# A change to a kernel

A Trainium2 kernel in raw Bass. Each change is traced through the code before it is run; then its result is given, and at the end why.

## The inputs

From the reference program:

~~~python
kernel_name = 'mk_decoder_postln_d2_seqx_r4_0fb831'
~~~

The reference program's inputs, by name, type and shape:

~~~text
x: float32 [8, 256, 256]
ctx_1024: float32 [8, 256, 256]
L0_attn_Wq: float32 [256, 256]
L0_attn_Wk: float32 [256, 256]
L0_attn_Wv: float32 [256, 256]
L0_attn_Wo: float32 [256, 256]
L0_attn_bo: float32 [256]
L0_attn_ln_g: float32 [256]
L0_attn_ln_b: float32 [256]
L0_attn_q_gamma: float32 [64]
L0_attn_k_gamma: float32 [64]
L0_xattn_wq_w: float32 [256, 1024]
L0_xattn_wq_b: float32 [1024]
L0_xattn_wk_w: float32 [256, 1024]
L0_xattn_wk_b: float32 [1024]
L0_xattn_wv_w: float32 [256, 1024]
L0_xattn_wv_b: float32 [1024]
L0_xattn_mk: float32 [1, 128, 1024]
L0_xattn_mv: float32 [1, 128, 1024]
L0_xattn_wo_w: float32 [1024, 256]
L0_xattn_wo_b: float32 [256]
L0_ffn_gamma: float32 [256]
L0_ffn_beta: float32 [256]
L0_ffn_Wr: float32 [256, 8]
L0_ffn_br: float32 [8]
L0_ffn_W1: float32 [8, 256, 1024]
L0_ffn_b1: float32 [8, 1024]
L0_ffn_W2: float32 [8, 1024, 256]
L0_ffn_b2: float32 [8, 256]
L1_attn_A_log: float32 [256, 16]
L1_attn_D: float32 [256]
L1_attn_dt_proj_w: float32 [256, 64]
L1_attn_dt_proj_b: float32 [256]
L1_attn_x_proj_w: float32 [64, 256]
L1_attn_B_proj_w: float32 [16, 256]
L1_attn_C_proj_w: float32 [16, 256]
L1_xattn_Wq: float32 [256, 256]
L1_xattn_bq: float32 [256]
L1_xattn_Wk: float32 [256, 256]
L1_xattn_bk: float32 [256]
L1_xattn_Wv: float32 [256, 256]
L1_xattn_bv: float32 [256]
L1_xattn_Wo: float32 [256, 256]
L1_xattn_bo: float32 [256]
L1_ffn_Wg: float32 [256, 8]
L1_ffn_Wu: float32 [8, 256, 512]
L1_ffn_Wd: float32 [8, 512, 256]
L1_ffn_W1: float32 [256, 512]
L1_ffn_W2: float32 [512, 256]
~~~

## The kernel

This version passes the check below. Parts that the changes do not touch are left out, as marked.

~~~python
import concourse.bass as bass
from concourse import mybir
from contextlib import ExitStack
ALU = mybir.AluOpType
ACT = mybir.ActivationFunctionType
AX = mybir.AxisListType
TOP_K = 2
SLOTS = 256
LN_EPS = 1e-5
RMS_EPS = 1e-8
SCALE = 64 ** -0.5
DT_MIN, DT_MAX = 0.001, 0.1
def attention_layers(nc, sems, x_in, ctx_in, x, empty, w):
    fp32, fp32r = mybir.dt.float32, mybir.dt.float32r
    B, S, D = x_in.shape
    HX, MEM = 16, w["mvx"].shape[0]
    P0, PX = 2, HX // 2
    ND, KD = S // 128, D // 128
    KEYS = S + MEM
    KX = KEYS // 128
    U0, UX = 4 * P0, 4 * PX
    NS = B * U0
    UNITS = NS + B * UX
    SELF_PAIRS = B * P0
    assert ND == 2 and KD == 2 and KX == 3 and U0 == 8 and UX == 32
    RING, Q_RING, V_BUFS = 8, 4, 4
    R_LAG, N_LAG, T_LAG, V_LAG, O_LAG = 3, 3, 5, 11, 12
    ctx = ExitStack()
    with ctx:
        def sb(n, shape, dt=fp32):
            return ctx.enter_context(nc.sbuf_tensor(f"a_{n}", shape, dt))
# ... lines 32 to 52 left out
        pexp = sb("pexp", [128, RING, KEYS])
        pT = sb("pT", [128, 2, 2, KX, S])
# ... lines 55 to 72 left out
        ident = sb("ident", [128, 128])
        zero = sb("zero", [1, D])
        minus_half = sb("minus_half", [128, ND])
        rms_step = sb("rms_step", [128, ND * 8])
        rms = sb("rms", [128, ND * 8])
        rms_root = sb("rms_root", [128, ND * 8])
        st = {n: sb(f"st_{n}", [128, ND, 6]) for n in ("x", "x1", "xo")}
        mv = {n: sb(f"mv_{n}", [128, ND, 2]) for n in ("x", "x1", "xo")}
        root = {n: sb(f"root_{n}", [128, ND]) for n in ("x", "x1", "xo")}
# ... lines 82 to 98 stand in the diff
        def pair_at(v, lag):
            return (v - lag) // 4 if v >= lag and (v - lag) % 4 == 0 and (v - lag) // 4 < UNITS // 4 else None
        JOBS_AT = {}
        def put(v, kind, b, part=0, parts=1):
            if 0 <= b < B:
                JOBS_AT.setdefault(v, []).append((kind, b, part, parts))
        for t in range(-3, B + 3):
            v = U0 * t
            put(v, "xnT", t + 2)
            put(v + 2, "oself", t - 2)
            put(v + 4, "qkT0", t + 1)
            put(v + 5, "qkT1", t + 1)
            put(v + 5, "vs", t + 2)
            put(v + 6, "qk0", t + 2)
            put(v + 7, "qk1", t + 2)
        for i in range(-1, B + 1):
            v = NS + UX * i
            for at, kind, b in ((0, "k6", i), (1, "k7", i), (2, "q3", i), (11, "q4", i), (16, "q5", i), (16, "ctxT", i + 1), (17, "q6", i),
                                (18, "q7", i), (19 if i >= 0 else 17, "x1T", i + 1), (19, "k0", i + 1), (20, "k1", i + 1), (21, "k2", i + 1), (22, "k3", i + 1),
                                (23, "k4", i + 1), (24, "q0", i + 1), (29, "q1", i + 1), (30, "k5", i + 1), (31, "q2", i + 1)):
                put(v + at, kind, b)
            for p in range(PX):
                put(v + 3 + p, "ox", i - 1, p, PX)
            for s in range(ND):
                for part in range(KD):
                    put(v + 12 + 2 * s + part, f"v{s}1", i, part, KD)
# ... lines 125 to 131 stand in the diff
        for v in range(FIRST, END):
            m = pair_at(v, V_LAG)
            for kind, b, part, parts in JOBS_AT.get(v, []) + ([("pv", m, 0, 1)] if m is not None else []):
                if part == 0:
                    if kind in FIXED and v <= SHARED_TO:
                        bank = FIXED[kind]
                    elif v < HELD_TO:
                        bank = 5
                    else:
                        bank = min((5, 6, 7), key=lambda n: (busy_to.get(n, FIRST) >= v, order[n]))
                    BANK[kind, b] = bank
                    BEFORE[kind, b] = last_in.get(bank)
                    last_in[bank] = (kind, b)
                    order[bank] = len(BANK)
                    busy_to[bank] = v + parts - 1
                if part == parts - 1 and kind != "pv":
                    NUMBER[kind, b] = len(NUMBER)
# ... lines 149 to 155 stand in the diff
        SPLIT_DONE = {name: n + 1 for n, (name, c, v) in enumerate(CHUNKS)}
        staged = {"wqkv": pT[:].rearrange("p a b c s -> p (a b c s)")[:, 0:KD * 3 * D].rearrange("p (k n) -> p k n", k=KD),
                  "wo0": stage[:, 0:KD * D].rearrange("p (k n) -> p k n", k=KD), "mk": stage[:].rearrange("p (k n) -> p k n", k=PX),
                  "wk": vx[:, 0:KD, :], "wv": vx[:, 0:KD, :], "wq": vx[:, 0:KD, :],
                  "wox": scratch[:, 0:PX * D].rearrange("p (k n) -> p k n", k=PX)}
        split = {"wo0": wo0, "wk": [t[:] for t in wk], "wv": [t[:] for t in wv], "wq": [t[:] for t in wq],
                 "mk": [t[:, :, S:KEYS] for t in ks], "wox": wox}
# ... lines 163 to 179 left out
        c_low = sem("c_low"); x1_low = sem("x1_low"); k_low = sem("k_low"); q_low = sem("q_low"); vx_ready = sem("vx_ready")
        scores_raw = sem("scores_raw"); maxed = sem("maxed"); exped = sem("exped"); recip = sem("recip"); normed = sem("normed")
        pt_raw = sem("pt_raw"); pt_copied = [sem("pt_copied0"), sem("pt_copied1")]
        o_raw = sem("o_raw"); o_high = sem("o_high"); o_split = sem("o_split")
        def wait_drained(eng, job):
            kind, b = job
            if kind == "pv":
                eng.wait_ge(o_split, b + 1)
            elif kind == "xnT":
                eng.wait_ge(high, HIGH[job] + 1)
            elif kind in ("qk0", "qk1"):
                eng.wait_ge(qk_normed, 2 * b + int(kind[2]) + 1)
            elif kind in ("qkT0", "qkT1"):
                eng.wait_ge(qk_low, 2 * b + int(kind[3]) + 1)
            elif kind == "vs":
                eng.wait_ge(vs_ready, b + 1)
            elif kind == "oself":
                eng.wait_ge(x1_sum, b + 1)
            elif kind == "ctxT":
                eng.wait_ge(c_low, b + 1)
            elif kind == "x1T":
                eng.wait_ge(x1_low, b + 1)
            elif kind == "ox":
                eng.wait_ge(xo_sum, b + 1)
            elif kind[0] == "k":
                eng.wait_ge(k_low, PX * b + int(kind[1]) + 1)
            elif kind[0] == "q":
                eng.wait_ge(q_low, PX * b + int(kind[1]) + 1)
            else:
                eng.wait_ge(vx_ready, 4 * b + 2 * int(kind[2]) + int(kind[1]) + 1)
        def copy_pt(eng, copy, u):
            n, m = pt_of(u), u // 4
            eng.wait_ge(pt_raw, n + 1)
            if m >= 2:
# ... lines 214 to 222 stand in the diff
                token_rows = lambda a, b: a[b].rearrange("(t p) d -> p t d", p=128)
                sp.dma_start(rows(0), token_rows(x_in, 0)).then_inc(x_loaded[0], 16)
                sp.dma_start(gb[:, 0, :], w["ln_g"]).then_inc(s_gb, 16)
                sp.dma_start(gb[:, 1, :], w["ln_b"]).then_inc(s_gb, 16)
                sp.dma_start(staged["wqkv"], w["wqkv"]).then_inc(w_loaded["wqkv"], 16)
# ... lines 228 to 254 left out
            def _(pool):
                nc.gpsimd.memset(ident[:], 0.0).then_inc(s_gc, 1)
# ... lines 257 to 261 left out
                def norm(u):
                    pool.wait_ge(recip, u // 2 + 1)
                    n, r = keys_of(u), u % RING
                    nc.gpsimd.tensor_tensor(pexp[:, r, 0:n], pexp[:, r, 0:n], rsum[:, r:r + 1].to_broadcast([128, n]), ALU.mult).then_inc(normed, 1)
# ... lines 266 to 270 left out
                def low_rows(b):
                    pool.wait_ge(high, HIGH["xnT", b] + 1)
                    nc.gpsimd.tensor_tensor(xT[1][:], xnf[:], xT[0][:], ALU.subtract).then_inc(xT_low, 1)
                def add_bias(b, bias, done):
                    nc.gpsimd.tensor_tensor(rows(b), rows(b), bias[:].unsqueeze(1).to_broadcast([128, ND, D]), ALU.add).then_inc(done, 1)
# ... lines 276 to 302 left out
            def _(act):
# ... lines 304 to 307 left out
                def drain(kind, b):
# ... lines 309 to 311 left out
                    if kind == "xnT":
# ... lines 313 to 316 left out
                        for dst in (xnf, xT[0]):
                            for k in range(KD):
                                last = nc.scalar.activation(dst[:, k, :], bank[:, k * S:(k + 1) * S], ACT.Identity, bias=gb[:, 1, k:k + 1], scale=gb[:, 0, k:k + 1])
                        last.then_inc(high, 1)
                    elif kind in ("qk0", "qk1"):
                        nc.scalar.activation(sq[:, int(kind[2]), :], bank[:], ACT.Square).then_inc(squared, 1)
                    elif kind in ("qkT0", "qkT1"):
                        for n, dst in enumerate((qself, kself)):
                            last = nc.scalar.activation(dst[0][:, b % 2, :, tok(int(kind[3]))], bank[:, 256 * n:256 * n + 256].rearrange("p (m s) -> p m s", m=P0),
                                                        ACT.Copy, scale=qkg[:, n:n + 1])
                        last.then_inc(high, 1)
                    elif kind == "vs":
                        if b >= V_BUFS:
                            act.wait_ge(o_raw, P0 * (b - V_BUFS) + P0)
                        nc.scalar.copy(vself[:, b % V_BUFS], by_nd(bank[:])).then_inc(vs_ready, 1)
                    elif kind == "ctxT":
                        nc.scalar.copy(cT[0][:], by_kd(bank[:])).then_inc(high, 1)
                    elif kind == "x1T":
                        nc.scalar.copy(xT[0][:], by_kd(bank[:])).then_inc(high, 1)
                    elif kind[0] == "k":
                        p = int(kind[1])
                        nc.scalar.activation(ks[0][:, p, 0:S], bank[:, 0:S], ACT.Identity, bias=bkx[:, p:p + 1]).then_inc(high, 1)
                    elif kind[0] == "q":
                        p = int(kind[1])
                        nc.scalar.activation(qs[0][:, p % Q_RING, :], bank[:, 0:S], ACT.Identity, bias=bqx[:, p:p + 1]).then_inc(high, 1)
                def exponentials(u):
                    n, r = keys_of(u), u % RING
# ... lines 344 to 350 stand in the diff
                    nc.scalar.activation(rms_root[:], rms[:], ACT.Ln).then_inc(rms_log, 1)
                    act.wait_ge(rms_log, b + 1)
                    nc.scalar.activation(rms_root[:], rms_root[:], ACT.Exp, scale=-0.5).then_inc(rms_guess, 1)
                def high_part(n, name, c):
                    act.wait_ge(w_loaded[name], 16)
# ... lines 356 to 359 left out
                    nc.scalar.copy(chunk_of(name, c, split[name][0]), src).then_inc(w_high, 1)
                for v in range(FIRST, END):
                    t, r = v // U0, v % U0
                    if v == FIRST + 5:
                        act.wait_ge(w_loaded["wqkv"], 16)
                        nc.scalar.copy(wqkv[0], staged["wqkv"]).then_inc(qkv_high, 1)
                    if r == 2 and 0 <= t + 1 < B:
                        take_rms(t + 1)
                    m = pair_at(v, O_LAG)
                    if m is not None:
# ... lines 370 to 377 stand in the diff
                    u = pt_at(v)
                    if u is not None and pt_of(u) % 2 == 1:
                        copy_pt(act, nc.scalar.copy, u)
                    if v in CHUNK_AT:
                        high_part(*CHUNK_AT[v])
                    if v == NS - 16:
# ... lines 384 to 386 left out
            def _(dve):
                def job(kind, b):
                    dve.wait_ge(job_raw, NUMBER[kind, b] + 1)
                    return ps[BANK[kind, b]]
                def first_reader(kind, b):
                    bank = job(kind, b)
                    if kind == "oself":
# ... lines 394 to 398 left out
                    else:
                        s, half = int(kind[1]), int(kind[2])
                        of = slice(half * 512, half * 512 + 512)
                        nc.vector.tensor_tensor(vx[:, s, of], bank[:], bvx[:, of], ALU.add).then_inc(vx_ready, 1)
                def low_part(kind, b):
                    dve.wait_ge(high, HIGH[kind, b] + 1)
                    bank = ps[BANK[kind, b]]
                    if kind in ("qkT0", "qkT1"):
                        of = tok(int(kind[3]))
# ... lines 408 to 436 left out
                def sum_squares(b, s):
                    dve.wait_ge(squared, 2 * b + s + 1)
                    nc.vector.tensor_reduce(rms[:, s * 8:s * 8 + 8], sq[:, s, :].rearrange("p (h d) -> p h d", d=64), AX.X, ALU.add).then_inc(sq_sum, 1)
# ... lines 440 to 445 left out
                    nc.vector.scalar_tensor_tensor(rms_root[:], rms_step[:], 1.5, rms_root[:], ALU.add, ALU.mult).then_inc(rms_done, 1)
                def norm_qk(b, s):
                    dve.wait_ge(rms_done, b + 1)
                    bank = ps[BANK[f"qk{s}", b]]
                    nc.vector.tensor_tensor(sq[:, s, :].rearrange("p (h d) -> p h d", d=64), bank[:].rearrange("p (h d) -> p h d", d=64),
# ... lines 451 to 460 stand in the diff
                        nc.vector.reciprocal(rsum[:, u % RING:u % RING + 2], sums[:, u % RING:u % RING + 2]).then_inc(recip, 1)
                    m = pair_at(v, O_LAG)
                    if m is not None:
                        dve.wait_ge(o_high, m + 1)
                        parts = [t_[:, m % P0, :] for t_ in oTs] if m < SELF_PAIRS else [t_[:, m % PX, :] for t_ in oT]
                        nc.vector.tensor_tensor(parts[1], ps[BANK["pv", m]][:, 0:S], parts[0], ALU.subtract).then_inc(o_split, 1)
# ... lines 467 to 475 left out
                    for kind, b in DONE_AT.get(v, []):
                        if kind[0] == "o" or kind[0:2] in ("v0", "v1"):
                            first_reader(kind, b)
                        elif kind in WITH_HIGH and kind != "xnT":
                            low_part(kind, b)
                    u = pt_at(v)
                    if u is not None and pt_of(u) % 2 == 0:
                        copy_pt(dve, nc.vector.tensor_copy, u)
                    if 0 <= t + 3 < B:
# ... lines 485 to 490 left out
                        if r == 6:
                            if b >= 1:
                                dve.wait_ge(job_raw, NUMBER["xnT", b - 1] + 1)
# ... lines 494 to 523 left out
            def _(pe):
# ... lines 525 to 532 left out
                def transposed(bank, src):
                    for k in range(KD):
                        for s in range(ND):
                            last = nc.tensor.transpose(bank[:, k * S + s * 128:k * S + s * 128 + 128], src[:, s, k * 128:k * 128 + 128], ident[:])
                    return last
                def scores(u):
                    p, s = u // 4 % (P0 if u < NS else PX), u // 2 % 2
                    n = keys_of(u)
                    if u < NS:
                        pe.wait_ge(qk_low, 2 * (u // U0) + 2)
                        q, k = [t[:, u // U0 % 2, p, :] for t in qself], [t[:, u // U0 % 2, p, :] for t in kself]
                    else:
# ... lines 545 to 556 stand in the diff
                    n = pt_of(u)
# ... lines 558 to 571 stand in the diff
                    pe.wait_ge(pt_copied[0], n // 2)
                    pe.wait_ge(pt_copied[1], n // 2)
                    if BEFORE["pv", m] is not None:
                        wait_drained(pe, BEFORE["pv", m])
                    if m < SELF_PAIRS:
                        kx, p, vals = ND, m % P0, vself[:, m // P0 % V_BUFS]
                        pe.wait_ge(vs_ready, m // P0 + 1)
                    else:
                        i, p = (m - SELF_PAIRS) // PX, m % PX
                        kx, vals = KX, vx[:]
                        pe.wait_ge(vx_ready, 4 * i + (2 if p < PX // 2 else 4))
                    for k in range(kx):
                        for h in range(2):
                            last = nc.tensor.matmul(ps[BANK["pv", m]][64 * h:64 * h + 64, 0:S], vals[:, k, p * 128 + 64 * h:p * 128 + 64 * h + 64],
                                                    pT[:, m % 2, h, k, :], start=(k == 0), stop=(k == kx - 1))
                    last.then_inc(o_raw, 1)
                def run_job(kind, b, part, parts):
                    bank = ps[BANK[kind, b]]
                    if part == 0 and BEFORE[kind, b] is not None:
                        wait_drained(pe, BEFORE[kind, b])
                    if kind == "xnT":
                        pe.wait_ge(ln_done["x"], b + 1)
                        last = transposed(bank, xn)
                    elif kind == "vs":
# ... lines 596 to 607 left out
                    elif kind == "oself":
                        pe.wait_ge(w_low, SPLIT_DONE["wo0"])
                        pe.wait_ge(o_split, P0 * b + P0)
# ... lines 611 to 618 left out
                    elif kind == "ox":
                        pe.wait_ge(o_split, SELF_PAIRS + PX * b + part + 1)
                        pe.wait_ge(w_low, SPLIT_DONE["wox"])
                        for s in range(ND):
                            last = product(bank[:, s * D:s * D + D], [(both(oT, lambda t: t[:, part, tok(s)]), both(wox, lambda t: t[:, part, :]))],
                                           start=(part == 0 and s == 0), stop=(part == PX - 1 and s == ND - 1))
# ... lines 625 to 633 left out
                    else:
                        s, half, k = int(kind[1]), int(kind[2]), part
                        pe.wait_ge(c_low, b + 1)
                        last = product(bank[:], [(both(cT, lambda t: t[:, k, tok(s)]), both(wv, lambda t: t[:, k, half * 512:half * 512 + 512]))],
                                       start=(k == 0), stop=(k == KD - 1))
                    if part == parts - 1:
                        last.then_inc(job_raw, 1)
                pe.wait_ge(s_gc, 3)
# ... lines 642 to 649 stand in the diff
                    if u is not None:
                        transpose_weights(u)
                    m = pair_at(v, V_LAG)
                    if m is not None:
                        weighted_values(m)
def moe_layer(nc, block, sems, name, x, x_out, ready, arrivals, early_loads, w_router, b_router, ln_rows, w_up, b_up, w_down, b_down, table, results, act, shared, renorm):
# ... lines 656 to 661 left out
    TILES_SHARED = T // SLOTS if shared else 0
# ... lines 663 to 668 left out
    assert 2 * DOUBLES + SINGLES == HALVES and DOUBLES >= SINGLES
    ORDER = list(range(TILES_ROUTED))
    assert TILES_SHARED % 2 == 0 and KD == 2 and FT % 4 == 0
    AHEAD = 3 if FT > 4 else 2
    X_STEP = FT - 2
    assert X_STEP > FT - 1 - AHEAD and (shared or 3 < FT - AHEAD)
# ... lines 675 to 699 left out
    RING = 4
# ... lines 701 to 703 left out
    Y_BUFS, B_BUFS = 4, 4
    assert TILES_SHARED % Y_BUFS == 0
    def rows_ready(eng):
        for of, count in ready:
            eng.wait_ge(of, count)
    ctx = ExitStack()
    with ctx:
        def sb(n, shape, dt=fp32):
            return ctx.enter_context(nc.sbuf_tensor(f"{name}_{n}", shape, dt))
# ... lines 713 to 723 left out
        ident = sb("ident", [128, 128])
# ... lines 725 to 806 left out
        ps = [ctx.enter_context(nc.psum_tensor(f"{name}_ps{n}", [128, 512], fp32)) for n in range(8)]
# ... lines 808 to 823 left out
        def low_ready(eng, n, c):
            eng.wait_ge(w_low_dve if on_dve(n, c) else w_low_pool, lows_to(n, c, on_dve(n, c)))
        def hidden_ready(eng, m):
            if m >= FIRST_SINGLE:
                eng.wait_ge(h_whole, m - FIRST_SINGLE + 1)
            else:
                eng.wait_ge(h_split, m + FT + 2)
# ... lines 831 to 856 left out
        def _(sp):
# ... lines 858 to 872 left out
            def load_weights(j):
                n, half, wb = weights_of(j)
                at = TILES_SHARED + ORDER[j - TILES_SHARED]
# ... lines 876 to 914 left out
            for of, count in last_landed:
                sp.wait_ge(of, count)
            result_rows = results[0:2 * T, :].rearrange("(p t n) d -> p t n d", t=TT, n=2)
            if arrivals is not None:
                for part, done in zip(arrived_parts, arrived_sems):
                    sp.dma_start(arrived_rows[:, part], result_rows[:, part]).then_inc(done, 16)
            else:
                for n, part in enumerate(PARTS):
                    sp.dma_start(fin[:, part], result_rows[:, part]).then_inc(s_fin[n], 16)
                for n, part in enumerate(PARTS):
# ... lines 925 to 928 left out
                    sp.dma_start(by_tile(x_out)[:, part, :], x[:, part, :]).then_inc(s_out, 16)
                sp.wait_ge(s_out, 16 * len(PARTS))
        @block.gpsimd
        def _(pool):
            rows_ready(pool)
            nc.gpsimd.memset(ident[:], 0.0).then_inc(s_ident, 1)
# ... lines 935 to 1025 left out
        def _(act_e):
# ... lines 1027 to 1030 left out
            def high_part(weights, tile, c):
# ... lines 1032 to 1040 left out
                nc.scalar.copy(chunk(c, (w1s[wb][0], w2s[wb][0])), chunk(c, arrived(n))).then_inc(w_high, 1)
# ... lines 1042 to 1046 left out
            for g in range(GROUPS):
# ... lines 1048 to 1051 left out
                for t in range(g * GROUP, (g + 1) * GROUP):
# ... lines 1053 to 1055 left out
                    nc.scalar.copy(xT_r[:, t % 2, :, :], ps_h[t % 2][:, 0:KD * 128].rearrange("p (k n) -> p k n", k=KD)).then_inc(s_ev, 1)
# ... lines 1057 to 1064 left out
            nc.scalar.activation(prob[:], prob[:], ACT.Exp).then_inc(s_exp, 1)
# ... lines 1066 to 1069 left out
            def hidden(j, ft):
                number, half, wb = weights_of(j)
                hid = ps_hid[ft % RING][:, 0:columns(j)]
                if parts_of(j) == 1:
                    if b_up is None:
                        act_e.wait_ge(h_raw, j * FT + ft + 1)
                        act_e.wait_ge(h_used, j * FT + ft + 2 + FT - RING)
                        nc.scalar.activation(hs_whole[:, ft % RING, :], hid, act).then_inc(h_whole, 1)
# ... lines 1078 to 1081 left out
                nc.scalar.activation(hid, hid, act,
                                     bias=b1[:, number % B_BUFS, ft:ft + 1] if b_up is not None else 0.0).then_inc(h_act, 1)
                if high_on_act(j, ft):
                    n = j * FT + ft
                    act_e.wait_ge(h_act, n + 1)
                    act_e.wait_ge(h_used, n + 2 + FT - RING)
                    if b_up is not None:
                        act_e.wait_ge(bias_ready, j + 1)
                        nc.scalar.activation(hs[0][:, ft % RING, 0:columns(j)], hid, ACT.Identity, bias=nb1[:, wb, ft:ft + 1]).then_inc(h_high_act, 1)
                    else:
                        nc.scalar.copy(hs[0][:, ft % RING, 0:columns(j)], hid).then_inc(h_high_act, 1)
# ... lines 1093 to 1102 left out
            def split_x_high(j):
                act_e.wait_ge(xT_raw, j + 3)
                view = ps_t[:, 0:KD * SLOTS].rearrange("p (k n) -> p k n", k=KD)
                if parts_of(j) == 2:
                    nc.scalar.copy(xT[:, j % 2, 0], view).then_inc(xT_high, 1)
                else:
                    nc.scalar.copy(xT_whole[:, j % 2], view[:, :, 0:128]).then_inc(xT_split, 1)
# ... lines 1110 to 1140 left out
        def _(dve):
# ... lines 1142 to 1282 left out
            def weights_of_slots():
                dve.wait_ge(s_weights, 1)
                nc.vector.tensor_reduce(row_w[:], ps_wt.rearrange("p v n -> p n v"), AX.X, ALU.add).then_inc(weighted, 1)
# ... lines 1286 to 1342 left out
            def split_hidden(j, ft):
                number, half, wb = weights_of(j)
                n, r, of = j * FT + ft, ft % RING, slice(0, columns(j))
                hid = ps_hid[r][:, of]
                if parts_of(j) == 1:
                    if b_up is not None:
# ... lines 1349 to 1355 left out
                        dve.wait_ge(h_used, n + 2 + FT - RING)
# ... lines 1357 to 1365 left out
                else:
                    dve.wait_ge(h_act, n + 1)
                    dve.wait_ge(h_used, n + 2 + FT - RING)
                    if b_up is not None:
                        nc.vector.tensor_scalar(hs[0][:, r, of], hid, nb1[:, wb, ft:ft + 1], None, ALU.add).then_inc(h_high, 1)
                    else:
                        nc.vector.tensor_copy(hs[0][:, r, of], hid).then_inc(h_high, 1)
                    dve.wait_ge(h_high, n + 1 - on_act)
                if b_up is not None:
                    nc.vector.scalar_tensor_tensor(hs[1][:, r, of], hid, nb1[:, wb, ft:ft + 1], hs[0][:, r, of], ALU.add, ALU.subtract).then_inc(h_split, 1)
                else:
                    nc.vector.tensor_tensor(hs[1][:, r, of], hid, hs[0][:, r, of], ALU.subtract).then_inc(h_split, 1)
# ... lines 1378 to 1451 left out
        def _(pe):
# ... lines 1453 to 1524 left out
            def up(j, ft):
                number, half, wb = weights_of(j)
                n = j * FT + ft
                of = slice(ft * 128, (ft + 1) * 128)
# ... lines 1529 to 1589 left out
def state_space_and_linear_layers(nc, block, sems, used_sems, x, arrivals, early, S, w, ctx_in, lw):
# ... lines 1591 to 1593 left out
    N = w["a_log"].shape[2]
    R = w["dt_w"].shape[0]
    W = 512
    CH, NB, TC = T // W, W // S, W // 128
    UNITS = CH * N
# ... lines 1599 to 1605 left out
    def experts_done(eng):
        for of, count in last_landed:
            eng.wait_ge(of, count)
    ctx = ExitStack()
    with ctx:
        def sb(n, shape, dt=fp32):
            return ctx.enter_context(nc.sbuf_tensor(f"s_{n}", shape, dt))
# ... lines 1613 to 1618 left out
        ident = sb("ident", [128, 128])
# ... lines 1620 to 1641 left out
        xnT = sb("xnT", [128, 2, KD, S])
# ... lines 1643 to 1668 left out
        SEQS, ND = T // S, S // 128
# ... lines 1670 to 1722 left out
        def _(pool):
            experts_done(pool)
            nc.gpsimd.memset(ident[:], 0.0).then_inc(s_gc, 1)
# ... lines 1726 to 1776 left out
            def add_bias(c, half):
                b = c * 2 + half
                pool.wait_ge(j_raw, NUMBER[f"X{half}.{c}"] + 1)
# ... lines 1780 to 1824 left out
        def _(act):
# ... lines 1826 to 1830 left out
            def columns(c, half):
                b = taken(f"T{half}.{c}")
                at = c % 2 * W + half * 256
                nc.scalar.copy(xT[:, :, at:at + 256].rearrange("p k (t s) -> p t k s", t=2),
                               b.rearrange("p (t k s) -> p t k s", t=2, k=KD)).then_inc(j_act, 1)
            def projected(c):
# ... lines 1837 to 1839 left out
                nc.scalar.copy(rbc[:, cols(c)], b).then_inc(j_act, 1)
            def softplus(c):
                act.wait_ge(j_dve, COUNT[f"D1.{c}"])
                nc.scalar.activation(delta[:, :, cols(c)], delta[:, :, cols(c)], ACT.Exp).then_inc(dt_exp, 1)
                act.wait_ge(dt_exp, c + 2)
                nc.scalar.activation(delta[:, :, cols(c)], delta[:, :, cols(c)], ACT.Ln, bias=one[:, 0:1]).then_inc(dt_soft, 1)
            def first_softplus(k):
                act.wait_ge(j_dve, COUNT[f"D{k}.0"])
                nc.scalar.activation(delta[:, k, cols(0)], delta[:, k, cols(0)], ACT.Exp).then_inc(dt_exp, 1)
                act.wait_ge(dt_exp, k + 1)
                nc.scalar.activation(delta[:, k, cols(0)], delta[:, k, cols(0)], ACT.Ln, bias=one[:, 0:1]).then_inc(dt_soft, 1)
# ... lines 1851 to 1860 left out
            def row_of_b(u):
                act.wait_ge(bc_in[u % BC_RING], 16 * (u // BC_RING) + 16)
                act.wait_ge(inp_ready, u + 1)
                nc.scalar.copy(b_ps[:], bc_rows[:, u % BC_RING, 0, :]).then_inc(b_copied, 1)
# ... lines 1865 to 1874 left out
            def columns_again(c, half):
                b = taken(f"X{half}.{c}")
                nc.scalar.copy(xnT[:, half], b.rearrange("p (k s) -> p k s", k=KD)).then_inc(j_act, 1)
# ... lines 1878 to 1882 left out
            def total(c):
                act.wait_ge(y_total, c + 1)
                nc.scalar.copy(ysum[:, c % 2, :], y_ps[:]).then_inc(y_copied, 1)
            def rows_back(c, half):
                b = taken(f"Y{half}.{c}")
                t = c * TC + half * 2
                nc.scalar.copy(x[:, t:t + 2, :], b.rearrange("p (t d) -> p t d", t=2)).then_inc(j_act, 1)
            def linear(job, b):
                p = taken(f"{job}.{b}")
                halves_of = p.rearrange("p (k s) -> p k s", k=KD)
                if job == "LcT":
                    nc.scalar.copy(cT[:], halves_of).then_inc(j_act, 1)
# ... lines 1895 to 1898 left out
                elif job == "Lv":
                    nc.scalar.copy(lv[:], halves_of).then_inc(j_act, 1)
                elif job == "LkR":
                    nc.scalar.copy(kR[:], halves_of).then_inc(j_act, 1)
# ... lines 1903 to 1906 left out
                elif job == "LM":
                    nc.scalar.copy(cwo[:], halves_of).then_inc(j_act, 1)
                elif job == "LW":
                    nc.scalar.copy(w2[:, b], halves_of).then_inc(j_act, 1)
                else:
                    nc.scalar.copy(lbias[:, b, :], p[:, 0:D]).then_inc(j_act, 1)
            def exponentials(b):
                act.wait_ge(k_maxed, b + 1)
                for m in range(KD):
                    last = nc.scalar.activation(kT[:, m, :], kT[:, m, :], ACT.Exp, bias=k_nmax[:, m:m + 1], accum_out=k_sums[:, m:m + 1])
                last.then_inc(k_exped, 1)
# ... lines 1918 to 1923 left out
            nc.scalar.activation(neg_a[:], neg_a[:], ACT.Exp).then_inc(a_exp, 1)
# ... lines 1925 to 1967 left out
            for half in range(2):
                of = slice(half * S, half * S + S)
                nc.scalar.copy(halves(ysum[:, LAST % 2, :])[:, :, of], halves(y_ps[:])[:, :, of]).then_inc(y_copied, 1)
# ... lines 1971 to 1973 left out
        def _(dve):
# ... lines 1975 to 2081 left out
            for u in range(UNITS):
# ... lines 2083 to 2087 left out
                for k in range(KD):
                    dve.wait_ge(inp_ready, u + 2 if u >= 1 else k + 1)
                    dve.wait_ge(decayed, 2 * u + k + 1)
                    of = slice(k * W, (k + 1) * W)
                    nc.vector.tensor_tensor_scan(h[:, u % H_RING, of], decay_ps[(2 * u + k) % 3][:], inp[:, u % I_RING, of], 0.0, ALU.mult, ALU.add).then_inc(scanned, 1)
# ... lines 2093 to 2106 left out
                if b is not None:
                    dve.wait_ge(j_act, COUNT[f"Lk.{b}"])
                    nc.vector.tensor_reduce(k_nmax[:], kT[:], AX.X, ALU.max, negate=True).then_inc(k_maxed, 1)
# ... lines 2110 to 2124 left out
        def _(pe):
# ... lines 2126 to 2134 left out
            def columns(c, half):
                bank = start(f"T{half}.{c}")
                pe.wait_ge(m_norm, half + 1 if c == 0 else c + 2)
                for t in range(2):
                    for k in range(KD):
                        at = t * 256 + k * 128
# ... lines 2141 to 2164 left out
            def rows_back(c, half):
                bank = start(f"Y{half}.{c}")
                pe.wait_ge(y_copied, c + 1 + half * (c == LAST))
                for t in range(2):
                    for k in range(KD):
                        at = t * 256 + k * 128
                        of = k * W + (half * 2 + t) * 128
                        last = nc.tensor.transpose(bank[:, at:at + 128], ysum[:, c % 2, of:of + 128], ident[:])
                last.then_inc(j_raw, 1)
            def columns_again(c, half):
# ... lines 2175 to 2179 left out
                for k in range(KD):
                    for t in range(ND):
                        at = k * S + t * 128
                        last = nc.tensor.transpose(bank[:, at:at + 128], x[:, b * ND + t, k * 128:k * 128 + 128], ident[:])
                last.then_inc(j_raw, 1)
            def attended(c, half):
                bank, b = start(f"Z{half}.{c}"), 2 * c + half
                pe.wait_ge(j_act, max(COUNT[f"X{half}.{c}"], COUNT[f"LW.{b}"]))
# ... lines 2188 to 2193 left out
            def linear(job, b):
                bank = start(f"{job}.{b}")
                if job == "LcT":
                    pe.wait_ge(cx_in[b % 2], 16 * (b // 2) + 16)
                    for k in range(KD):
                        for t in range(ND):
                            at = k * S + t * 128
# ... lines 2201 to 2210 left out
                elif job == "LkR":
                    pe.wait_ge(k_soft, b + 1)
                    for t in range(ND):
                        for m in range(KD):
                            at = t * D + m * 128
                            last = nc.tensor.transpose(bank[:, at:at + 128], kT[:, m, t * 128:t * 128 + 128], ident[:])
                elif job == "Lc":
                    pe.wait_ge(j_act, COUNT[f"LkR.{b}"])
                    for m in range(KD):
                        of = slice(m * 128, m * 128 + 128)
# ... lines 2221 to 2249 left out
            nc.tensor.matmul(b_ps[:], ident[:, 0:1].to_broadcast([128, 128]), rbc[:, cols(0)], start=True, stop=True).then_inc(b_copied, 1)
# ... lines 2251 to 2276 left out
def decoder(nc, a, out):
    fp32 = mybir.dt.float32
    B, S, D = a["x"].shape
# ... lines 2280 to 2292 left out
    with nc.sbuf_tensor("tokens", [128, T // 128, D], fp32) as tokens:
        attention_layers(nc, sems, a["x"], a["ctx"], tokens, tables, a)
        layer_ends()
        with nc.Block() as block:
            with ExitStack() as ctx:
# ... lines 2298 to 2308 left out
                rows_done = state_space_and_linear_layers(nc, block, sems, expert_sems, tokens, arrivals, (early, last_landed), S, a, a["ctx"], {n[2:]: t for n, t in a.items() if n.startswith("l_")})
            moe_layer(nc, block, sems, "m1", tokens, flat(out), rows_done, None, None, a["wr1"], None, None, a["up1"], None, a["down1"], None,
                      tables[1], results[1], ACT.Gelu, True, True)
def kernel(**inputs):
# ... lines 2313 to 2321 left out
    A, X, F0, F1, M, L = "L0_attn_", "L0_xattn_", "L0_ffn_", "L1_ffn_", "L1_attn_", "L1_xattn_"
# ... lines 2323 to 2349 left out
~~~

## The check

Each version is built for the chip and then run in the instruction-level simulator with its race detector on. The run must end, and the outputs must be finite and agree with the reference within bounds. A version can fail by a data race, a semaphore race, a deadlock, NaN or inf, wrong values, a read of memory that it has not written, or a refusal by the build. The simulator fills memory that was never written with NaN and refuses most reads of bytes that still belong to an earlier tile.

## Change 1, to the kernel above

~~~diff
--- before.py
+++ after.py
@@ -82,17 +82,29 @@
         nmax = sb("nmax", [128, RING])
         sums = sb("sums", [128, RING])
         rsum = sb("rsum", [128, RING])
-        ps = [ctx.enter_context(nc.psum_tensor(f"a_ps{n}", [128, 512], fp32)) for n in range(8)]
-        ps_s, PT_BANK, LAST_PT_BANK = ps[0:3], 3, 4
+        ps_all = ctx.enter_context(nc.psum_tensor("a_ps", [128, 8, 512], fp32))
+        ps = [ps_all[:, n, :] for n in range(8)]
+        PT_BANK, SELF_PV_BANK = 4, 3
         rows = lambda b: x[:, ND * b:ND * b + ND, :]
         tok = lambda s: slice(s * 128, s * 128 + 128)
         by_kd = lambda a: a.rearrange("p (k s) -> p k s", k=KD)
         by_nd = lambda a: a.rearrange("p (t d) -> p t d", t=ND)
-        score_bank = lambda u: u % 3
+        score_bank = lambda u: u % 3 if u < NS else u % 4
         pt_of = lambda u: u // 2 if u < NS else NS // 2 + u - NS
         pts_of_pair = lambda m: 2 * m + 2 if m < SELF_PAIRS else NS // 2 + 4 * m + 4 - NS
-        pt_bank = lambda n: ps[PT_BANK if n < NS // 2 else PT_BANK + n % 2]
+        beside_scores = lambda n: n >= NS // 2 and n % 2 == 1
         keys_of = lambda u: S if u < NS else KEYS
+        assert NS % 4 == 0 and KX * 128 == KEYS and KEYS + 128 <= 512
+        def scores_at(v):
+            return (v,) if 0 <= v < NS and v % 2 == 0 else (v, v + 2) if NS <= v < UNITS and v % 4 == 0 else ()
+        def maxima_at(v):
+            if 0 <= v < NS:
+                return (v, v + 1) if v % 2 == 0 else ()
+            return {0: (v, v + 1), 1: (v + 1, v + 2)}.get(v % 4, ()) if NS <= v < UNITS else ()
+        def exponentials_at(v):
+            if 0 <= v < NS:
+                return (v,)
+            return {0: (v,), 1: (v, v + 1), 2: (v + 1,), 3: ()}[v % 4] if NS <= v < UNITS else ()
         def pt_at(v):
             u = v - T_LAG
             return u if 0 <= u < UNITS and (u >= NS or u % 2 == 1) else None
@@ -125,7 +137,7 @@
                     put(v + 25 + 2 * s + part, f"v{s}0", i + 1, part, KD)
         FIRST, END = -24, UNITS + 18
         NUMBER, BANK, BEFORE, HIGH, DONE_AT = {}, {}, {}, {}, {}
-        FIXED = {"qk0": 6, "qkT0": 6, "qk1": 7, "qkT1": 7, "xnT": 5, "vs": 5, "oself": 5, "pv": LAST_PT_BANK}
+        FIXED = {"qk0": 6, "qkT0": 6, "qk1": 7, "qkT1": 7, "xnT": 5, "vs": 5, "oself": 5, "pv": SELF_PV_BANK}
         WITH_HIGH = ("xnT", "qkT0", "qkT1", "ctxT", "x1T") + tuple(f"k{p}" for p in range(PX)) + tuple(f"q{p}" for p in range(PX))
         last_in, order, busy_to = {}, {5: -3, 6: -2, 7: -1}, {}
         HELD_TO, SHARED_TO = NS - 10, NS - 8
@@ -149,7 +161,7 @@
                     DONE_AT.setdefault(v, []).append((kind, b))
                     if kind in WITH_HIGH:
                         HIGH[kind, b] = len(HIGH)
-        LAST_IN_PT_BANK = max(b for kind, b in BANK if kind == "pv" and BANK[kind, b] == LAST_PT_BANK)
+        LAST_IN_SELF_PV_BANK = max(b for kind, b in BANK if kind == "pv" and BANK[kind, b] == SELF_PV_BANK)
         CHUNKS = [("wo0", 0, 2)] + [("wk", c, 5 + 3 * c) for c in range(4)] + [("mk", c, 16 + 2 * c) for c in range(2)] \
             + [("wv", c, 20 + 3 * c) for c in range(4)] + [("wq", c, 34 + 3 * c) for c in range(4)] + [("wox", c, NS + 18 + 2 * c) for c in range(4)]
         CHUNK_AT = {v: (n, name, c) for n, (name, c, v) in enumerate(CHUNKS)}
@@ -214,9 +226,11 @@
                 eng.wait_ge(o_raw, m - 1)
             s = u // 2 % 2
             if u < NS:
-                copy(pT[:, m % 2, :, 0:ND, tok(s)], pt_bank(n)[:].rearrange("p (h k s) -> p h k s", h=2, k=ND)).then_inc(pt_copied[n % 2], 1)
+                copy(pT[:, m % 2, :, 0:ND, tok(s)], ps[PT_BANK].rearrange("p (h k s) -> p h k s", h=2, k=ND)).then_inc(pt_copied[n % 2], 1)
+            elif beside_scores(n):
+                copy(pT[:, m % 2, u % 2, :, tok(s)], ps_all[:, 0:KX, KEYS:KEYS + 128]).then_inc(pt_copied[n % 2], 1)
             else:
-                copy(pT[:, m % 2, u % 2, :, tok(s)], pt_bank(n)[:, 0:KEYS].rearrange("p (k s) -> p k s", k=KX)).then_inc(pt_copied[n % 2], 1)
+                copy(pT[:, m % 2, u % 2, :, tok(s)], ps[PT_BANK][:, 0:KEYS].rearrange("p (k s) -> p k s", k=KX)).then_inc(pt_copied[n % 2], 1)
         with nc.Block() as block:
             @block.sync
             def _(sp):
@@ -344,7 +358,7 @@
                     act.wait_ge(maxed, u + 1)
                     if u >= RING:
                         act.wait_ge(pt_raw, pt_of(u - RING) + 1)
-                    nc.scalar.activation(pexp[:, r, 0:n], ps_s[score_bank(u)][:, 0:n], ACT.Exp, bias=nmax[:, r:r + 1],
+                    nc.scalar.activation(pexp[:, r, 0:n], ps[score_bank(u)][:, 0:n], ACT.Exp, bias=nmax[:, r:r + 1],
                                          accum_out=sums[:, r:r + 1]).then_inc(exped, 1)
                 def take_rms(b):
                     act.wait_ge(rms_max, b + 1)
@@ -370,8 +384,8 @@
                         act.wait_ge(o_raw, m + 1)
                         dst = oTs[0][:, m % P0, :] if m < SELF_PAIRS else oT[0][:, m % PX, :]
                         nc.scalar.copy(dst, ps[BANK["pv", m]][:, 0:S]).then_inc(o_high, 1)
-                    if 0 <= v < UNITS:
-                        exponentials(v)
+                    for u in exponentials_at(v):
+                        exponentials(u)
                     for kind, b in DONE_AT.get(v, []):
                         if kind[0] != "o" and kind[0:2] not in ("v0", "v1"):
                             drain(kind, b)
@@ -451,10 +465,9 @@
                                             rms_root[:, s * 8:s * 8 + 8].unsqueeze(2).to_broadcast([128, 8, 64]), ALU.mult).then_inc(qk_normed, 1)
                 for v in range(FIRST, END):
                     t, r = v // U0, v % U0
-                    if v % 2 == 0 and 0 <= v < UNITS:
-                        for u in (v, v + 1):
-                            dve.wait_ge(scores_raw, u + 1)
-                            nc.vector.tensor_reduce(nmax[:, u % RING:u % RING + 1], ps_s[score_bank(u)][:, 0:keys_of(u)], AX.X, ALU.max, negate=True).then_inc(maxed, 1)
+                    for u in maxima_at(v):
+                        dve.wait_ge(scores_raw, u + 1)
+                        nc.vector.tensor_reduce(nmax[:, u % RING:u % RING + 1], ps[score_bank(u)][:, 0:keys_of(u)], AX.X, ALU.max, negate=True).then_inc(maxed, 1)
                     u = v - R_LAG
                     if u % 2 == 0 and 0 <= u < UNITS:
                         dve.wait_ge(exped, u + 2)
@@ -545,12 +558,17 @@
                         pe.wait_ge(k_low, (u - NS) // 4 + 1)
                         pe.wait_ge(q_low, (u - NS) // 4 + 1)
                         q, k = [t[:, p % Q_RING, :] for t in qs], [t[:, p, :] for t in ks]
-                    if u >= 2:
-                        pe.wait_ge(exped, u - 1)
+                    if u < NS:
+                        if u >= 2:
+                            pe.wait_ge(exped, u - 1)
+                    else:
+                        pe.wait_ge(exped, max(u - 2, NS))
+                        if u == NS + 2:
+                            pe.wait_ge(o_split, LAST_IN_SELF_PV_BANK + 1)
                     for a, b in ((0, 0), (1, 0), (0, 1)):
                         for h in range(2):
                             of = slice(64 * h, 64 * h + 64)
-                            last = nc.tensor.matmul(ps_s[score_bank(u + h)][:, 0:n], q[a][of, tok(s)], k[b][of, :], start=(a == 0 and b == 0), stop=(b == 1))
+                            last = nc.tensor.matmul(ps[score_bank(u + h)][:, 0:n], q[a][of, tok(s)], k[b][of, :], start=(a == 0 and b == 0), stop=(b == 1))
                             if b == 1:
                                 last.then_inc(scores_raw, 1)
                 def transpose_weights(u):
@@ -558,14 +576,13 @@
                     pe.wait_ge(normed, u + 1)
                     if 1 <= n <= NS // 2:
                         pe.wait_ge(pt_copied[(n - 1) % 2], (n - 1) // 2 + 1)
-                    elif n == NS // 2 + 1:
-                        pe.wait_ge(o_split, LAST_IN_PT_BANK + 1)
-                    elif n >= 2:
+                    elif n >= NS // 2 + 2:
                         pe.wait_ge(pt_copied[n % 2], n // 2)
                     units = ((u - 1, 0), (u, S)) if u < NS else ((u, 0),)
                     for g, at in units:
                         for k in range(keys_of(u) // 128):
-                            last = nc.tensor.transpose(pt_bank(n)[:, at + k * 128:at + k * 128 + 128], pexp[:, g % RING, k * 128:k * 128 + 128], ident[:])
+                            to = ps[k][:, KEYS:KEYS + 128] if beside_scores(n) else ps[PT_BANK][:, at + k * 128:at + k * 128 + 128]
+                            last = nc.tensor.transpose(to, pexp[:, g % RING, k * 128:k * 128 + 128], ident[:])
                     last.then_inc(pt_raw, 1)
                 def weighted_values(m):
                     n = pts_of_pair(m)
@@ -642,8 +659,8 @@
                 for v in range(FIRST, END):
                     if v == NS:
                         pe.wait_ge(s_bias, 80)
-                    if v % 2 == 0 and 0 <= v < UNITS:
-                        scores(v)
+                    for u in scores_at(v):
+                        scores(u)
                     for job in JOBS_AT.get(v, []):
                         run_job(*job)
                     u = pt_at(v)
~~~

### Trace

1. Hunks, in diff order.
 - PSUM layout: eight tensors become `ps_all` [128, 8, 512] with views. Transposed weights go to bank 4 and self `pv` to bank 3. Cross scores use `u % 4`. The helpers `beside_scores`, `scores_at`, `maxima_at` and `exponentials_at` are new.
 - `FIXED["pv"]` and `LAST_IN_SELF_PV_BANK`: renamed, now bank 3.
 - `copy_pt`: odd cross transposes are read from `ps_all[:, 0:KX, KEYS:KEYS + 128]`.
 - `exponentials` and its loop: bank view and order.
 - DVE maxima loop: order and banks.
 - `scores`: new waits on `exped` and `o_split`.
 - `transpose_weights`: waits and destinations.
 - PE loop: `scores_at`.

2. Space and legality. `ps_all` takes 8 × 2 KiB = 16 KiB per partition, all of PSUM, the same as eight separate banks. Each `ps[n]` is one 2 KiB bank. KEYS = 384, so columns 384:512 fit in one bank and a transpose output of 128 fp32 stays inside it. The three-bank copy source is 3 × 128 per partition, with partition in dim 0, read by ACT; one PSUM input. Its destination `pT[:, m % 2, u % 2, :, tok(s)]` is also 3 × 128. These are legal.

3. Self phase. Maxima for v, v+1 at even v, one exponential per v, and scores at even v are as before. Banks stay `u % 3`, and `exped >= u - 1` stays. Transposes use bank 4, each waiting for the previous copy; self `pv` uses bank 3. The two roles have only exchanged banks.

4. Handover at v = NS. Is bank 3 still held by `pv` when cross scores take it? `scores(NS)` waits `exped >= NS`, so all self exponentials are done, and it writes banks 0 and 1 (NS is a multiple of 4). `scores(NS+2)` writes banks 2 and 3 and waits `o_split >= LAST_IN_SELF_PV_BANK + 1`. Bank 3 takes pairs with 4m + 11 <= NS - 8, and their split runs at 4m + 12 < NS on DVE. Closed by that wait, and it cannot stall.

5. Score reuse inside the cross phase. Take base = NS + 4. `scores(base)` writes banks 0, 1 and waits `exped >= base - 2`, which covers units base-4 and base-3, the former occupants. `scores(base+2)` waits `exped >= base`, covering base-2 and base-1. Since `exponentials` waits `maxed`, the maxima reads are covered too. Score columns are safe.

6. Could the new order deadlock? At v = base, PE issues four units' scores. DVE takes maxima base, base+1 at base and base+2, base+3 at base+1. ACT takes base at base, base+1 and base+2 at base+1, base+3 at base+2. The `exped >= base` wait needs unit base-1, exponentiated at v = base-2. The ring wait for unit base+3 needs the transpose of base-5, issued by PE at v = base; that transpose needs `normed` from earlier steps. Reciprocal at base+3 needs `exped >= base+2`, available from base+1. No cycle shows in the printed lines.

7. Transpose buffers and counts. NS/2 = 4B is even, so n = NS/2 goes to bank 4 and waits for n-1 through the first branch. n = NS/2 + 1 goes beside the scores with no copy wait; its columns 384:512 had no earlier user, since self scores fill only 0:256. From NS/2 + 2, `pt_copied[n % 2] >= n // 2` means transpose n-2 has been copied, and n-2 is the last user of the same place. Byte reuse is safe. `weighted_values` still counts both parities.

8. Accumulate bits. Do transposes into banks 0..2 disturb an open score group? The three score matmuls per head are issued completely in one `scores` call, and PE matmuls complete in program order, so no group is open when a transpose comes. Closed by the loop `for a, b in ((0, 0), (1, 0), (0, 1))` finishing first.

9. Who else uses banks 0..2 during an odd cross transpose? Unit u is transposed at v = u + 5. First case: u = NS+1, n = NS/2 + 1, v = NS+6. At v = NS+4 PE issued scores for units NS+4 to NS+7 into banks 0 to 3. The transposes now write `ps[k][:, KEYS:KEYS + 128]` for k = 0, 1, 2. Readers of these banks are DVE's `tensor_reduce(... ps[score_bank(u)][:, 0:keys_of(u)] ...)` for NS+4 to NS+6 and ACT's `Exp` on the same.

10. What orders PE against those reads? The transpose waits only `normed >= NS+2`, which follows the reciprocal of an older pair. PE's latest score wait was `exped >= NS+4`, covering units up to NS+3. No printed wait covers `maxed` or `exped` of NS+4 to NS+6. At v = NS+5 PE transposes NS into bank 4, again waiting only on `normed`. Nothing printed makes bank 0 quiet.

11. A later case is tighter. With base = NS+8, unit u = NS+3 is transposed at v = NS+8, the same PE step as `scores(NS+8)` and `scores(NS+10)`. `scores_raw` releases DVE's reduction of bank 0 while PE continues to the transpose into bank 0. `normed >= NS+4` belongs to older units. The bytes are disjoint (0:384 against 384:512), but the bank and all four quadrants are the same.

12. Does disjointness save it? The Trainium skill's PSUM page says that two different engines accessing one bank and quadrant collide even at disjoint columns, with no arbitration, and that guards must be by bank and quadrant. Reads against reads are included.

13. The copies add further pairs. ACT's odd `copy_pt` reads columns 384:512 of banks 0..2. At v = NS+8 it follows `exponentials(NS+8)`, while DVE may take the maxima of NS+9 (bank 1) and NS+10 (bank 2) without waiting for the copy. At v = NS+10 it follows `exponentials(NS+11)`; PE's `scores(NS+12)` waits only `exped >= NS+10` and can write bank 0 while ACT copies from it. `pt_copied[1]` is awaited by the next odd transpose, not by these scores. The old code placed all transposes in banks 3 and 4, so none of these pairs existed.

14. Weighing. Bytes, counts, handover and progress close. What stays open is bank sharing: PE transposes against DVE maxima and ACT exponentials, and ACT copies against DVE reads and PE scores, with no semaphore between them from v = NS+6 on. If only byte overlap were tracked, the version would run correctly; the check, though, counts a PSUM bank conflict as a race. The forecast is a data race, first at the transposes beside the cross scores.

Verdict before the run: it fails with a data race (chance of passing: 34 in 100).

### Result

The version failed with a data race.

~~~text
PsumBankConflict: PSUM bank conflict (core 0): PE WRITE(a_ps) and the earlier DVE READ(a_ps) both use PSUM bank 1, partitions 0-31, and nothing orders them: the earlier instruction is DVE instruction #339 and engine PE is only synchronized with DVE instructions through #338.
Prior Instruction I-3660 : DVE TensorReduce wait:S[a_scores_raw]>=70 out=[dt.float32@a_nmax_set+5:[[8, 128], [1, 1]]] in=[dt.float32@a_ps_set+512:[[4096, 128], [1, 384]]] op=AluOpType.max axis=AxisListType.X negate=True  update:S[a_maxed]++1
Current Instruction I-6594 :  PE Matmult out=[dt.float32@a_ps_set+896:[[4096, 128], [1, 128]]] in=[dt.float32@a_ident_set:[[128, 128], [1, 128]], dt.float32@a_pexp_set+512:[[3072, 128], [1, 128]]] start_tensor_calc=True stop_tensor_calc=True is_transpose=True tile_size=(128, 128) tile_position=(0, 0) 
~~~

## Trying a fix

Steps 9 and 10 found this. The prior TensorReduce (`a_scores_raw` >= 70, `a_ps+512`) is unit 69's maxima in bank 1; the current transpose writes `a_ps+896`, column 384 there, from `a_pexp+512`: ring slot 1, k = 1. Sending every cross transpose to `PT_BANK` supplies separation by bank.

~~~diff
--- before.py
+++ after.py
@@ -93,7 +93,6 @@
         pt_of = lambda u: u // 2 if u < NS else NS // 2 + u - NS
         pts_of_pair = lambda m: 2 * m + 2 if m < SELF_PAIRS else NS // 2 + 4 * m + 4 - NS
-        beside_scores = lambda n: n >= NS // 2 and n % 2 == 1
         keys_of = lambda u: S if u < NS else KEYS
-        assert NS % 4 == 0 and KX * 128 == KEYS and KEYS + 128 <= 512
+        assert NS % 4 == 0 and KX * 128 == KEYS and KEYS <= 512
         def scores_at(v):
             return (v,) if 0 <= v < NS and v % 2 == 0 else (v, v + 2) if NS <= v < UNITS and v % 4 == 0 else ()
@@ -228,6 +227,4 @@
             if u < NS:
                 copy(pT[:, m % 2, :, 0:ND, tok(s)], ps[PT_BANK].rearrange("p (h k s) -> p h k s", h=2, k=ND)).then_inc(pt_copied[n % 2], 1)
-            elif beside_scores(n):
-                copy(pT[:, m % 2, u % 2, :, tok(s)], ps_all[:, 0:KX, KEYS:KEYS + 128]).then_inc(pt_copied[n % 2], 1)
             else:
                 copy(pT[:, m % 2, u % 2, :, tok(s)], ps[PT_BANK][:, 0:KEYS].rearrange("p (k s) -> p k s", k=KX)).then_inc(pt_copied[n % 2], 1)
@@ -575,13 +572,10 @@
                     n = pt_of(u)
                     pe.wait_ge(normed, u + 1)
-                    if 1 <= n <= NS // 2:
+                    if n >= 1:
                         pe.wait_ge(pt_copied[(n - 1) % 2], (n - 1) // 2 + 1)
-                    elif n >= NS // 2 + 2:
-                        pe.wait_ge(pt_copied[n % 2], n // 2)
                     units = ((u - 1, 0), (u, S)) if u < NS else ((u, 0),)
                     for g, at in units:
                         for k in range(keys_of(u) // 128):
-                            to = ps[k][:, KEYS:KEYS + 128] if beside_scores(n) else ps[PT_BANK][:, at + k * 128:at + k * 128 + 128]
-                            last = nc.tensor.transpose(to, pexp[:, g % RING, k * 128:k * 128 + 128], ident[:])
+                            last = nc.tensor.transpose(ps[PT_BANK][:, at + k * 128:at + k * 128 + 128], pexp[:, g % RING, k * 128:k * 128 + 128], ident[:])
                     last.then_inc(pt_raw, 1)
                 def weighted_values(m):
~~~

Banks 0 to 3 now hold only cross scores, guarded by `exped`, and the four-bank score ring stays. Bank 4 holds one transpose group at a time: transpose n waits for copy n-1, counted (n-1)//2+1 on its parity's semaphore. The new risk is a cycle, since PE at step v now needs the copy from step v-1; the printed lines show none, as that copy needs only transposes already issued. Left-out waits and a hidden second fault remain possible. Chance of passing: 85 in 100.

The patched version passed the check.

The pair of the message is now separated by bank: the transposes write bank 4 while unit 69's maxima read bank 1. Nothing was run on a chip. The patch cures the fault. It gives up the second transpose buffer: each group waits for the copy before it.

"Banks 0 to 3 now hold only cross scores" is false for the self phase: banks 0 to 2 hold self scores, bank 3 self `pv`. "That copy needs only transposes already issued" is also false: for m >= 2 it waits on `o_raw`.

## Why change 1 failed

The rule that decides the case is in the message and on the Trainium skill's PSUM page: two engines must not use one bank and quadrant at once, and disjoint columns do not help. A run on a chip could go wrong: the page reports a collision error and wrong reads when such accesses overlap in time. In the original kernel, transposes in banks 3 and 4, apart from scores in 0 to 2, protected this.

The trace in hindsight. The forecast was right. Steps 9 and 10 decided it, with step 12's bank rule.

Step 10 is false in "again waiting only on `normed`" and "Nothing printed makes bank 0 quiet". Its sentence "No printed wait covers `maxed` or `exped` of NS+4 to NS+6" is false for NS+4 and holds for NS+5 and NS+6. The transpose of NS has n = NS/2, so it also waits `pt_copied[(n - 1) % 2]`. That copy is ACT's, at v = NS+4, after `exponentials(NS+4)`, which waits for that unit's maximum. This likely explains why bank 1, not bank 0, is reported.

Step 13 is false in saying that `scores(NS+12)` "waits only `exped >= NS+10`". The printed code also waits `k_low` and `q_low` for at least 4 there. Those counts belong to projections issued by v = NS+2, so they do not order ACT's copy at v = NS+10, and the pair stays open in the printed lines.

The result settles that disjoint columns do not excuse the sharing. No run reported step 13's copy conflicts; the patched version lacks them, because its copies read bank 4 while cross scores use 0 to 3.

To carry over. When a change makes an engine read or write free columns of a PSUM bank, list every engine's access to that bank and quadrant. For each pair on two different engines, find the wait or chain of waits that orders it, since disjoint columns do not prevent a bank conflict.
